# A change to a kernel

A Trainium2 kernel in raw Bass. Each change is traced through the code before it is run; then its result is given, and at the end why.

## The inputs

From the reference program:

~~~python
kernel_name = 'mk_audio_tower_d1_tok_audfeat512_r4_8d91f5'
~~~

The reference program's inputs, by name, type and shape:

~~~text
x: float32 [64, 196, 96]
L0_tok_kv_w: float32 [1152, 96]
L0_tok_kv_g: float32 [1152]
L0_tok_kv_b: float32 [1152]
L0_tok_kv_m: float32 [1152]
L0_tok_kv_v: float32 [1152]
L0_tok_q_w: float32 [384, 96]
L0_tok_q_g: float32 [384]
L0_tok_q_b: float32 [384]
L0_tok_q_m: float32 [384]
L0_tok_q_v: float32 [384]
L0_tok_proj_w: float32 [128, 768]
L0_tok_proj_g: float32 [128]
L0_tok_proj_b: float32 [128]
L0_tok_proj_m: float32 [128]
L0_tok_proj_v: float32 [128]
L0_tok_attention_biases: float32 [12, 196]
L0_tok_bias_idxs: int32 [49, 196]
L0_attn_W_Q: float32 [128, 128]
L0_attn_W_K: float32 [128, 128]
L0_attn_W_V: float32 [128, 128]
L0_attn_W_G: float32 [128, 128]
L0_attn_W_O: float32 [128, 128]
L0_attn_gn_weight: float32 [128]
L0_attn_gn_bias: float32 [128]
L0_ffn_gate_w: float32 [128, 16]
L0_ffn_w1: float32 [16, 128, 512]
L0_ffn_b1: float32 [16, 512]
L0_ffn_w2: float32 [16, 512, 128]
L0_ffn_b2: float32 [16, 128]
L0_ffn_sw1: float32 [128, 512]
L0_ffn_sb1: float32 [512]
L0_ffn_sw2: float32 [512, 128]
L0_ffn_sb2: float32 [128]
~~~

## The kernel

This version passes the check below. Parts that the changes do not touch are left out, as marked.

~~~python
import math
from contextlib import ExitStack
import numpy as np
import concourse.bass as bass
from concourse import mybir
F32 = mybir.dt.float32
BF16 = mybir.dt.bfloat16
I32 = mybir.dt.int32
ALU = mybir.AluOpType
ACT = mybir.ActivationFunctionType
AX = mybir.AxisListType
ds = bass.ds
B, RES, STRIDE = 64, 14, 2
N = RES * RES
# ... lines 15 to 22 left out
CH = 5
CR = -(-ROWS // CH)
D = 128
T2 = 2 * NQ
NP = B // 2
T = B * NQ
EPS = 1e-5
RH, RD = 8, 16
TG = 4
NG = NP // TG
# ... lines 33 to 44 left out
def chunk_rows(c):
    return min(CR, ROWS - c * CR)
def build(nc, d, out):
    with ExitStack() as ctx:
        tok_scope = ExitStack()
        scope = [ctx]
        def sb(name, shape, dt=F32):
            return scope[0].enter_context(nc.sbuf_tensor(name, shape, dt))
# ... lines 53 to 69 left out
        same_expert = sb("same_expert", [128, 128])
        before = sb("before", [128, 128])
        iota_slot = sb("iota_slot", [T2, SB_])
        tok_col = sb("tok_col", [T2, 1])
# ... lines 74 to 79 stand in the diff
        q_w = sb("q_w", [KD, H, C])
        k_w = sb("k_w", [KD, H, C])
        par_qk = sb("par_qk", [KD, 4, 2 * H])
        s_qk = sb("s_qk", [KD, 2, 2 * H])
# ... lines 84 to 102 left out
        bias_neg = sb("bias_neg", [CR, CH, N])
        bias_low = sb("bias_low", [CR, 2, CH, N])
# ... lines 105 to 107 left out
        probs = sb("probs", [CR, 2, CH, N])
        neg_max = sb("neg_max", [CR, 2, CH])
# ... lines 110 to 117 left out
        tok_scope.close()
        scope[0] = ctx
        hn_t = sb("hn_t", [D, T])
        hn_g = [sb(f"hn_g{p}", [D, GT]) for p in range(2)]
# ... lines 122 to 133 stand in the diff
        scope[0] = ret_scope
        ln_t = sb("ln_t", [D, GT])
        k_t = sb("k_t", [D, GT])
        v_sb = sb("v_sb", [T2, TG, D])
        gate_all = sb("gate_all", [T2, NP, D])
# ... lines 139 to 177 left out
        b1 = [sb(f"b1{p}", [128, HC]) for p in range(RING)]
        b2 = [sb(f"b2{p}", [TH, D]) for p in range(RING)]
        ehid = [sb(f"ehid{p}", [128, HC, CAP]) for p in range(2)]
        y = [[sb(f"y{p}{s}", [TH, D]) for s in range(2)] for p in range(RING)]
# ... lines 182 to 196 stand in the diff
        out_sent = [sem(f"out_sent{p}") for p in range(2)]
        tok_in = [sem(f"tok_in{p}") for p in range(RING)]
        ew_in = [sem(f"ew_in{p}") for p in range(RING)]
        out_rows = out.rearrange("(i p) c -> p i c", p=T2)
        const_in = sem("const_in")
        par_in, wts_in = sem("par_in"), sem("wts_in")
        bias_back = sem("bias_back")
# ... lines 204 to 209 left out
        bank_read, parts_done = sem("bank_read"), sem("parts_done")
# ... lines 211 to 223 left out
        h_ready, h_copied = sem("h_ready"), sem("h_copied")
        dve_waited, pool_waited = sem("dve_waited"), sem("pool_waited")
        idx_flat = d["idx"].rearrange("q k -> (q k)")
        W7 = 7 * N
        def row_of_h(g):
            return h_all[:, g, :]
        with nc.Block() as block:
            @block.sync
            def _(sp):
# ... lines 233 to 242 left out
                def load_x(i, p):
                    sp.dma_start(x_t[p][0:C, :], d["x_t"][:, ds(i * 2 * N, 2 * N)]).then_inc(x_in[p], 16)
                    sp.dma_start(x_n[p][:, :, 0:C],
                                 d["x"][ds(i * 2, 2)].rearrange("b (s p) c -> p (b s) c", s=2)).then_inc(x_in[p], 16)
                load_x(0, 0)
                load_x(1, 1)
                for k in range(2, 9):
                    sp.wait_ge(bias_copied, k - 1)
                    for part in range(3):
                        sp.dma_start(bias_d[part, :, (k - 2) * W7:(k - 1) * W7],
                                     bias_out[32 * part:32 * part + H, k % 2, :]).then_inc(bias_stored[k % 2], 16)
                sp.wait_ge(bias_stored[0], 4 * 48)
                sp.wait_ge(bias_stored[1], 3 * 48)
                for part, o in ((0, bias_neg[:]), (1, bias_low[:, 0]), (2, bias_low[:, 1])):
                    flat = bias_d[part].rearrange("h (q k) -> (h q) k", k=N)
                    sp.dma_start(o[:, 0:CH - 1, :], flat[0:(CH - 1) * CR].rearrange("(c p) k -> p c k", p=CR)).then_inc(bias_back, 16)
                    sp.dma_start(o[0:chunk_rows(CH - 1), CH - 1, :], flat[(CH - 1) * CR:ROWS]).then_inc(bias_back, 16)
                for o, n in ((w_q, "w_q"), (w_k, "w_k"), (w_vg, "w_vg"), (w_o, "w_o"), (head_mask, "head_mask"), (decay, "decay"),
                             (gate_w, "gate_w"), (sw1, "sw1"), (sw2, "sw2"), (sb1, "sb1"), (same_expert, "same_expert"),
                             (before, "before"), (iota_slot, "iota_slot"), (tok_col, "tok_col"), (tile_num, "tile_num"), (diag, "diag")):
                    sp.dma_start(o[:], d[n]).then_inc(wts2_in, 16)
                for o, n in ((gn_w, "gn_w"), (gn_b, "gn_b"), (sb2, "sb2")):
                    sp.dma_start(o[:], d[n].partition_broadcast(T2)).then_inc(wts2_in, 16)
                with sp.Fori(1, NP // 2) as j:
                    for p in range(2):
                        sp.wait_ge(o_ready, 2 * (2 * j + p) - 2)
# ... lines 269 to 274 stand in the diff
                    sp.dma_start(w1[p][:], d["w1"][ds(e, 1)].rearrange("e d h -> (e d) h")).then_inc(ew_in[p], 16)
                    sp.dma_start(w2[p][:], d["w2"][ds(e, 1)].rearrange("e k c n -> (e k) c n")).then_inc(ew_in[p], 16)
                    sp.dma_start(b1[p][:], d["b1"][ds(e, 1)].rearrange("e k c -> (e k) c")).then_inc(ew_in[p], 16)
                    sp.dma_start(b2[p][:], d["b2"][ds(e, 1)].rearrange("e n -> (e n)").partition_broadcast(TH)).then_inc(ew_in[p], 16)
                for e in range(RING):
                    load_expert(e, e)
                with sp.Fori(0, NG // 2) as j:
                    for p in range(2):
                        sp.wait_ge(out_ready, 2 * j + p + 1)
                        sp.dma_start(out_rows[:, ds((2 * j + p) * TG, TG), :], out_g[p][:]).then_inc(out_sent[p], 16)
# ... lines 285 to 289 left out
                with sp.Fori(1, E // RING) as j:
# ... lines 291 to 295 left out
            def _(pool):
# ... lines 297 to 304 left out
                pool.wait_ge(h_copied, NP)
                pool.wait_ge(wts2_in, WTS2)
# ... lines 307 to 315 left out
                def gate_input(g):
                    pool.wait_ge(gn_ready, g + 1)
                    nc.gpsimd.tensor_tensor(ret_n[:], ret_n[:], gn_w[:].unsqueeze(1).to_broadcast([T2, TG, D]), ALU.mult).then_inc(pool_step, 1)
                    pool.wait_ge(pool_step, 2 * g + 1)
                    nc.gpsimd.tensor_tensor(ret_n[:], ret_n[:], gn_b[:].unsqueeze(1).to_broadcast([T2, TG, D]), ALU.add).then_inc(pool_step, 1)
                    pool.wait_ge(pool_step, 2 * g + 2)
                    zg = gate_all[:, ds(TG * g, TG), :]
                    nc.gpsimd.tensor_tensor(zg, ret_n[:], zg, ALU.add).then_inc(z_done, 1)
                for u in range(TG):
                    decay_b(0, u, first=True)
                with pool.Fori(1, NG) as g:
# ... lines 327 to 330 left out
                    decay_b(g, 3)
                    gate_input(g - 1)
                squares(NG - 1)
# ... lines 334 to 341 stand in the diff
                    nc.gpsimd.tensor_tensor(out_g[p][:], out_g[p][:], h_all[:, ds(TG * g, TG), :], ALU.add).then_inc(out_ready, 1)
                pool.wait_ge(sb2_added, 1)
                with pool.Fori(0, NG // 2) as j:
# ... lines 345 to 360 left out
                def before_scattered(e):
                    if not (isinstance(e, int) and e == 0):
                        pool.wait_ge(scattered, 32 * e)
                def scatter(e, p):
                    pool.wait_ge(y_done, 2 * e + 2)
                    pool.sem_inc(pool_waited, 1)
                    for s in range(2):
                        nc.gpsimd.indirect_dma_start(out=out, out_offset=bass.IndirectOffsetOnAxis(ap=idx_to[p][:, s:s + 1], axis=0),
                                                     in_=y[p][s][:], in_offset=None, compute_op=ALU.add).then_inc(scattered, 16)
# ... lines 370 to 375 left out
                with pool.Fori(1, E // RING - 1) as j:
# ... lines 377 to 383 left out
            def _(act):
# ... lines 385 to 387 left out
                for k in range(7):
                    if k >= 2:
                        act.wait_ge(bias_stored[k % 2], 48 * (k // 2))
                    for n in range(4):
                        act.wait_ge(bias_mm, 4 * k + n + 1)
                        last = nc.scalar.mul(bias_out[:, k % 2, n * 343:(n + 1) * 343], s_bank[n % 2][0:96, 0:343], -1.0)
                        last.then_inc(bank_read, 1)
                    act.wait_ge(bank_read, 4 * (k + 1))
                    act.sem_inc(bias_copied, 1)
                def exps(k, kp):
                    for c in range(CH):
                        m = chunk_rows(c)
                        act.wait_ge(ttr_done, CH * k + c + 1)
                        nc.scalar.activation(probs[0:m, kp, c, :], probs[0:m, kp, c, :], ACT.Exp,
                                             bias=neg_max[0:m, kp, c:c + 1], scale=-1.0).then_inc(exp_done, 1)
                def copy_px(k, b, banks):
                    for a in range(2):
                        act.wait_ge(px_ready, 2 * k + a + 1)
                        nc.scalar.copy(px_t[:, a * 6:(a + 1) * 6, b * NQ:(b + 1) * NQ],
                                       m_bank[banks[a]][0:CA, 0:6 * NQ].rearrange("p (h q) -> p h q", h=6)).then_inc(px_copied, 1)
                def copy_at(i):
                    for a in range(2):
                        act.wait_ge(at_ready, 2 * i + a + 1)
                        nc.scalar.copy(a_t[:, 3 * a:3 * a + 3, :],
                                       m_bank[1 + a][:, 0:3 * T2].rearrange("p (c t) -> p c t", c=3)).then_inc(at_copied, 1)
# ... lines 413 to 415 left out
                def body(i, first=False, last=False):
                    exps(2 * i + 1, 1)
                    if not first:
                        relu(i - 1)
                    copy_px(2 * i, 0, (0, 1))
                    if not last:
                        exps(2 * i + 2, 0)
                    copy_px(2 * i + 1, 1, (0, 2))
                    if not first:
                        copy_at(i - 1)
                exps(0, 0)
                body(0, first=True)
                with act.Fori(1, NP - 1) as i:
# ... lines 429 to 439 stand in the diff
                    if not (first and u < 1):
                        act.wait_ge(sb_done, k)
                    nc.scalar.copy(sc_tmp[:], bank[6][0:T2, 0:GT].rearrange("p (h t) -> p h t", h=TG)).then_inc(sb_copied, 1)
                def copy_lt(g):
                    act.wait_ge(lt_ready, g + 1)
                    nc.scalar.copy(ln_t[:], bank[0][:, 0:GT]).then_inc(lt_copied, 1)
                def copy_k(g):
                    act.wait_ge(k_ready, g + 1)
                    nc.scalar.copy(k_t[:], bank[2][:, 0:GT]).then_inc(k_copied, 1)
                def copy_vg(g):
                    for a in range(2):
                        act.wait_ge(vg_ready, 2 * g + a + 1)
                        vg = bank[3 + a][0:T2, :].rearrange("p (u v) -> p u v", u=2)
                        nc.scalar.copy(v_sb[:, 2 * a:2 * a + 2, :], vg[:, :, 0:D])
                        nc.scalar.copy(gate_all[:, ds(TG * g + 2 * a, 2), :], vg[:, :, D:2 * D]).then_inc(vg_copied, 1)
                def copy_ret(g, first=False):
# ... lines 456 to 458 left out
                    nc.scalar.copy(ret[:], bank[7][0:T2, :].rearrange("p (h r) -> p h r", r=RD)).then_inc(ret_copied, 1)
                def root_gn(g):
                    act.wait_ge(gvar_ready, g + 1)
                    nc.scalar.activation(gstd[:], gstd[:], ACT.Sqrt).then_inc(gstd_ready, 1)
                def retention(g, first=False, last=False):
# ... lines 464 to 466 left out
                    if not last:
                        root_ln(g + 1)
                    scores_b(g, 3)
                    if not last:
                        copy_lt(g + 1)
                    if not first:
                        root_gn(g - 1)
                    copy_ret(g, first)
# ... lines 475 to 481 stand in the diff
                retention(0, first=True)
# ... lines 483 to 489 stand in the diff
                def copy_zt(g, p, first=False):
                    act.wait_ge(zt_ready, g + 1)
                    if not first:
                        act.wait_ge(wo_ready, g - 1)
# ... lines 494 to 502 stand in the diff
                        silu(2 * j + p + 2, p)
                copy_zt(NG - 2, 0)
                copy_zt(NG - 1, 1)
                act.wait_ge(l_var, 1)
                nc.scalar.activation(rstd_all[:], rstd_all[:], ACT.Sqrt).then_inc(l_std, 1)
                def copy_hnt(g, p, first=False):
                    act.wait_ge(hnt_ready, g + 1)
                    if not first:
# ... lines 511 to 516 stand in the diff
                copy_hnt(0, 0, True)
                copy_hnt(1, 1, True)
                take_logits(0, 0)
                with act.Fori(1, NG // 2) as j:
# ... lines 521 to 524 left out
                act.wait_ge(lx_ready, 1)
                nc.scalar.activation(logit[:], logit[:], ACT.Exp).then_inc(le_ready, 1)
                def gelu_shared(g, p, first=False):
                    for c in range(HC):
                        act.wait_ge(sh_ready, HC * g + c + 1)
                        if c == 0 and not first:
                            act.wait_ge(shy_ready, g - 1)
                        nc.scalar.activation(hid[p][:, c, :], bank[c][:, 0:GT], ACT.Gelu_apprx_tanh, bias=sb1[:, c:c + 1]).then_inc(sh_gelu, 1)
                def take_shared(g, p, first=False):
                    act.wait_ge(shy_ready, g + 1)
                    if not first:
                        act.wait_ge(out_sent[p], 16 * ((g - p) // 2) if isinstance(g, int) else 8 * (g - p))
                    nc.scalar.copy(out_g[p][:], bank[5 + 2 * p][0:T2, :].rearrange("p (u c) -> p u c", u=TG)).then_inc(shy_taken, 1)
# ... lines 538 to 540 left out
                with act.Fori(1, NG // 2) as j:
# ... lines 542 to 551 left out
                def copy_tt(e, p):
                    act.wait_ge(tt_ready, e + 1)
                    nc.scalar.copy(tok_t[p][:], bank[0][:, 0:CAP]).then_inc(tt_copied, 1)
# ... lines 555 to 560 left out
                with act.Fori(0, E // RING - 1) as j:
# ... lines 562 to 569 left out
            def _(dve):
# ... lines 571 to 587 left out
                nc.vector.memset(bias_parts[:], 0.0).then_inc(parts_done, 1)
                dve.wait_ge(parts_done, 1)
                nc.vector.tensor_copy(bias_parts[:, :, 0, 0:H], bias_cols[:]).then_inc(parts_done, 1)
                dve.wait_ge(parts_done, 2)
                nc.vector.tensor_tensor(bias_rest[:], bias_cols[:], bias_parts[:, :, 0, 0:H], ALU.subtract).then_inc(parts_done, 1)
                dve.wait_ge(parts_done, 3)
                nc.vector.tensor_copy(bias_parts[:, :, 1, 0:H], bias_rest[:]).then_inc(parts_done, 1)
                dve.wait_ge(parts_done, 4)
                nc.vector.tensor_tensor(bias_rest[:], bias_rest[:], bias_parts[:, :, 1, 0:H], ALU.subtract).then_inc(parts_done, 1)
                dve.wait_ge(parts_done, 5)
                nc.vector.tensor_copy(bias_parts[:, :, 2, 0:H], bias_rest[:]).then_inc(parts_done, 1)
# ... lines 599 to 641 left out
                def add_bias(k, kp, first=False, chunks=range(CH)):
                    if not first and 0 in chunks:
                        dve.wait_ge(t_ready, 3 * k - 3)
                    for c in chunks:
                        m = chunk_rows(c)
                        if c % 2 == 0:
                            dve.wait_ge(s_ready, 3 * k + c // 2 + 1)
                            dve.sem_inc(dve_waited, 1)
                        ins = nc.vector.tensor_tensor_reduce(
                            out=probs[0:m, kp, c, :], in0=s_bank[c // 2][0:m, (c % 2) * N:(c % 2 + 1) * N],
                            in1=bias_neg[0:m, c, :], scale=1.0, scalar=3.0e38, op0=ALU.add, op1=ALU.min,
                            accum_out=neg_max[0:m, kp, c:c + 1])
                        ins.then_inc(ttr_done, 1)
# ... lines 655 to 660 left out
                def copy_g(i, g):
                    if True:
                        dve.wait_ge(g_ready, 3 * i + g + 1)
                        nc.vector.tensor_copy(g_t[:, :, 4 * g * NQ:4 * (g + 1) * NQ].rearrange("p b (h q) -> p h b q", h=4),
                                              m_bank[g][0:CA, 0:4 * T2].rearrange("p (h b q) -> p h b q", h=4, b=2)).then_inc(g_copied, 1)
# ... lines 666 to 675 left out
                def take_h(i):
                    dve.wait_ge(h_ready, i + 1)
                    nc.vector.tensor_tensor(row_of_h(i), m_bank[2][0:T2, 0:D], proj_shift[:], ALU.add).then_inc(h_copied, 1)
                def hard_swish(i, first=False):
                    dve.wait_ge(u_ready, i + 1)
                    if not first:
                        dve.wait_ge(at_ready, 2 * i)
                    nc.vector.scalar_tensor_tensor(out=o_a[:], in0=o_u[:], scalar=6.0, in1=o_sb[:], op0=ALU.min, op1=ALU.mult).then_inc(a_ready, 1)
                def body(i, first=False, second=False, last=False):
                    add_bias(2 * i + 1, 1, first=first)
                    copy_pt(2 * i, 0, 0)
                    copy_pt(2 * i, 0, 1)
                    if not last:
                        copy_g(i + 1, 0)
                        copy_g(i + 1, 1)
                    copy_pt(2 * i, 0, 2)
                    if not last:
                        copy_g(i + 1, 2)
                    for t in range(2):
                        copy_pt(2 * i + 1, 1, t)
                    if not last:
                        add_bias(2 * i + 2, 0, chunks=range(0, 2))
                    copy_pt(2 * i + 1, 1, 2)
                    if not last:
                        add_bias(2 * i + 2, 0, chunks=range(2, CH))
                    if not first:
                        hard_swish(i - 1, first=second)
# ... lines 703 to 725 stand in the diff
                    for u in range(TG):
                        nc.vector.bn_stats(stats[:, u, :], h_all[:, ds(TG * g + u, 1), :].rearrange("p a c -> p (a c)")).then_inc(ln_step, 1)
                    dve.wait_ge(ln_step, LN1 * g + TG)
                    dve.sem_inc(dve_waited, 1)
                    for u in range(TG):
                        nc.vector.bn_aggr(mean_var[:, u, :], stats[:, u, :]).then_inc(ln_step, 1)
                    dve.wait_ge(ln_step, LN1 * g + 2 * TG)
                    nc.vector.tensor_scalar_add(rstd[:], mean_var[:, :, 1], EPS).then_inc(var_ready, 1)
                def normalise(g, first=False):
                    dve.wait_ge(std_ready, g + 1)
                    nc.vector.reciprocal(rstd[:], rstd[:]).then_inc(ln_step, 1)
                    dve.wait_ge(ln_step, LN1 * g + LN1)
                    if not first:
                        dve.wait_ge(lt_ready, g)
                    for u in range(TG):
# ... lines 741 to 746 stand in the diff
                    dve.wait_ge(gn_step, GN1 * g + 1)
                    nc.vector.tensor_scalar(gmean[:], gmean[:], 1.0 / RD, None, ALU.mult).then_inc(gn_step, 1)
                    dve.wait_ge(gn_step, GN1 * g + 2)
                    nc.vector.tensor_tensor(ret_c[:], ret[:], gmean[:].unsqueeze(2).to_broadcast([T2, TG * RH, RD]), ALU.subtract).then_inc(c_ready, 1)
                def group_norm_b(g):
                    dve.wait_ge(sq_ready, g + 1)
                    nc.vector.tensor_reduce(gstd[:], ret_sq[:], AX.X, ALU.add).then_inc(gn_step, 1)
                    dve.wait_ge(gn_step, GN1 * g + 3)
                    nc.vector.tensor_scalar(gstd[:], gstd[:], 1.0 / RD, EPS, ALU.mult, ALU.add).then_inc(gvar_ready, 1)
                def group_norm_c(g, first=False):
                    dve.wait_ge(gstd_ready, g + 1)
                    nc.vector.reciprocal(gstd[:], gstd[:]).then_inc(gn_step, 1)
                    dve.wait_ge(gn_step, GN1 * g + 4)
                    if not first:
                        dve.wait_ge(z_done, g)
                    nc.vector.tensor_tensor(ret_n[:].rearrange("p u (h r) -> p (u h) r", h=RH), ret_c[:],
                                            gstd[:].unsqueeze(2).to_broadcast([T2, TG * RH, RD]), ALU.mult).then_inc(gn_ready, 1)
# ... lines 764 to 778 left out
                def retention(g, first=False, second=False, last=False):
# ... lines 780 to 786 left out
                    if not last:
                        moments(g + 1)
                    decay_a(g, 3)
                    if not last:
                        normalise(g + 1)
                    if not first:
                        group_norm_b(g - 1)
                        group_norm_c(g - 1, second)
# ... lines 795 to 802 stand in the diff
                retention(1, second=True)
                with dve.Fori(2, NG - 1) as g:
                    retention(g)
# ... lines 806 to 837 stand in the diff
                nc.vector.reciprocal(rstd_all[:], rstd_all[:]).then_inc(stats_done, 1)
                dve.wait_ge(stats_done, NG + 1)
# ... lines 840 to 845 stand in the diff
                                                      mean_all[:, ds(TG * g + u, 1)], rstd_all[:, ds(TG * g + u, 1)], ALU.subtract, ALU.mult)
                    ins.then_inc(hn_ready, 1)
                second_norm(0, 0, True)
                second_norm(1, 1, True)
                with dve.Fori(1, NG // 2) as j:
# ... lines 851 to 858 left out
                dve.wait_ge(lg_done, NG)
                then(nc.vector.tensor_reduce(lmax[:], logit[:], AX.X, ALU.max))
                nc.vector.tensor_tensor(logit[:], logit[:], lmax[:].unsqueeze(2).to_broadcast([T2, NP, E]), ALU.subtract).then_inc(lx_ready, 1)
                dve.wait_ge(le_ready, 1)
# ... lines 863 to 868 stand in the diff
                                      rows[:, :, D:ROW].rearrange("p (c j) e -> p c j e", j=TG)).then_inc(pr_ready, 1)
                nc.vector.memset(thr[:], 0)
                for k in range(1, 4):
                    nc.vector.memset(digit[:, 0, k - 1:k], k << 28)
                    nc.vector.memset(digit[:, 1, k - 1:k], (k ^ (k - 1)) << 28)
                dve.wait_ge(xp_ready, 1)
# ... lines 875 to 877 left out
                def search(q, base):
                    nc.vector.tensor_tensor(cand[:], thr[:].to_broadcast([128, 3]), digit[:, 0, :], ALU.bitwise_or).then_inc(step, 1)
                    dve.wait_ge(step, base + 1)
                    for k, hits in enumerate((above, equal, sel)):
                        ins = nc.vector.tensor_scalar(hits[:], xp[:], cand[:, k:k + 1].bitcast(F32), None, ALU.is_ge, ALU.add, accum_out=cnt[:, k:k + 1])
# ... lines 883 to 896 left out
                with dve.Fori(1, NG - 1) as g:
# ... lines 898 to 902 left out
                nc.vector.tensor_scalar(above[:], xp[:], t_f, None, ALU.is_gt, ALU.add, accum_out=col[:, 0:1])
                then(nc.vector.tensor_scalar(equal[:], xp[:], t_f, None, ALU.is_equal))
                then(nc.vector.tensor_tensor_scan(scan_e[:], equal[:], equal[:], 0.0, ALU.add, ALU.bypass))
                nc.vector.tensor_copy(col[:, 1:2], scan_e[:, GT - 1:GT]).then_inc(col_ready, 1)
                dve.wait_ge(off_ready, 1)
                then(nc.vector.tensor_scalar(col[:, 2:3], bank[6][:, 8:9], -1.0, float(CAP), ALU.mult, ALU.add))
                then(nc.vector.tensor_tensor(col[:, 2:3], col[:, 2:3], bank[6][:, 16:17], ALU.subtract))
                then(nc.vector.scalar_tensor_tensor(out=sel[:], in0=scan_e[:], scalar=col[:, 2:3], in1=equal[:], op0=ALU.is_le, op1=ALU.mult))
                then(nc.vector.tensor_tensor(sel[:], sel[:], above[:], ALU.add))
                then(nc.vector.tensor_tensor_scan(scan_s[:], sel[:], sel[:], 0.0, ALU.add, ALU.bypass))
                nc.vector.tensor_copy(col[:, 3:4], scan_s[:, GT - 1:GT]).then_inc(col_ready, 1)
                dve.wait_ge(off_ready, 2)
                then(nc.vector.tensor_scalar(col[:, 2:3], bank[6][:, 24:25], -256.0, None, ALU.add))
                nc.vector.scalar_tensor_tensor(out=scan_e[:], in0=scan_s[:], scalar=col[:, 2:3], in1=sel[:], op0=ALU.add, op1=ALU.mult).then_inc(slot_ready, 1)
                dve.wait_ge(slot_taken, 1)
                then(nc.vector.tensor_scalar(slot[:], bank[4][0:T2, :].rearrange("p (j m) -> p j m", j=TG), 255.0, None, ALU.add))
# ... lines 919 to 937 left out
                for g in range(2):
                    lt = list_t[:, g].rearrange("p e b -> p (e b)")
                    then(nc.vector.tensor_tensor(lt, bank[2 * g][0:EG * SA, 0:128], lt, ALU.add))
                then(nc.vector.tensor_tensor(list_t[:], list_t[:], diag[:].unsqueeze(1).to_broadcast([EG * SA, 2, EG, SB_]), ALU.mult))
                nc.vector.tensor_reduce(list_s[:], list_t[:].rearrange("p g e b -> p g b e"), AX.X, ALU.add).then_inc(list_done, 1)
# ... lines 943 to 945 left out
                def copy_idx(o, e):
                    for s in range(2):
                        ins = nc.vector.tensor_copy(o[:, s:s + 1], idx_all[:, ds(e + E * s, 1)])
# ... lines 949 to 951 left out
                def take_y(e, p, first=False, last=False):
                    dve.wait_ge(ey_ready, e + 1)
                    dve.wait_ge(ew_in[p], 64 * (e // RING + 1) if isinstance(e, int) else 16 * (e - p) + 64)
# ... lines 955 to 957 left out
                    for s in range(2):
                        nc.vector.tensor_tensor(y[p][s][:], bank[3][0:TH, s * D:(s + 1) * D], b2[p][:], ALU.add).then_inc(ey_taken, 1)
                    for s in range(2):
# ... lines 961 to 963 left out
                        nc.vector.tensor_scalar(y[p][s][:], y[p][s][:], tok[p][s][:, ds(D + e, 1)], None, ALU.mult).then_inc(y_done, 1)
# ... lines 965 to 972 left out
            def _(pe):
# ... lines 974 to 989 left out
                pe.wait_ge(parts_done, 6)
# ... lines 991 to 1012 left out
                def g_product(i, g, p, first=False):
                    if g == 0:
                        pe.wait_ge(x_in[p], 32 * (i // 2 + 1) if isinstance(i, int) else 16 * (i - p) + 32)
# ... lines 1016 to 1021 left out
                    elif not (isinstance(i, int) and i == 2):
                        pe.wait_ge(h_copied, i - 2)
# ... lines 1024 to 1028 left out
                def s_product(k, b, p, first=False, chunks=range(CH)):
                    for c in chunks:
                        m = chunk_rows(c)
                        if c % 2 == 0 and not first:
                            pe.wait_ge(ttr_done, CH * (k - 1) + min(c + 2, CH))
# ... lines 1034 to 1037 left out
                def turn_probs(k, kp, f0, first=False, groups=range(3)):
                    for t in groups:
                        pe.wait_ge(exp_done, CH * k + min(2 * t + 2, CH))
# ... lines 1041 to 1075 left out
                def body(i, p, first=False, last=False):
                    s_product(2 * i + 1, 1, p)
                    turn_probs(2 * i, 0, 0, first=first, groups=range(0, 2))
                    if not last:
                        g_product(i + 1, 0, 1 - p)
                        g_product(i + 1, 1, 1 - p)
                    turn_probs(2 * i, 0, 0, groups=range(2, 3))
                    if not last:
                        g_product(i + 1, 2, 1 - p)
                    def before_px0(a):
                        if not last:
                            pe.wait_ge(g_copied, 3 * (i + 1) + 1 + a)
                        else:
                            pe.wait_ge(o_read, 2 * i - 1 + a)
                    px_product(2 * i, 0, p, (0, 1), before_px0)
                    turn_probs(2 * i + 1, 1, 3, groups=range(0, 2))
                    if not last:
                        pe.wait_ge(g_copied, 3 * (i + 1) + 3)
                        s_product(2 * i + 2, 0, 1 - p, chunks=range(0, 2))
                    turn_probs(2 * i + 1, 1, 3, groups=range(2, 3))
                    if not last:
                        s_product(2 * i + 2, 0, 1 - p, chunks=range(2, CH))
                    def before_px1(a):
                        if a == 0:
                            pe.wait_ge(px_copied, 4 * i + 1)
                        elif last:
                            pe.wait_ge(h_copied, i - 1)
                    px_product(2 * i + 1, 1, p, (0, 2), before_px1)
                    if not first:
                        pe.wait_ge(px_copied, 4 * i + 2)
                        turn_a(i - 1, 0)
                    o_product(i, 0, first)
                    if not first:
                        pe.wait_ge(px_copied, 4 * i + 4)
                        turn_a(i - 1, 1)
                    o_product(i, 1, first)
                    if not first:
                        project(i - 1)
# ... lines 1114 to 1126 left out
                pe.wait_ge(o_read, 2 * NP)
                pe.wait_ge(h_copied, NP - 1)
# ... lines 1129 to 1131 left out
                pe.wait_ge(wts2_in, WTS2)
                pe.wait_ge(h_copied, NP)
# ... lines 1134 to 1193 left out
                def turn_z(g, p, first=False):
                    pe.wait_ge(zs_ready, g + 1)
                    if not first:
                        pe.wait_ge(zt_copied, g)
                    for u in range(TG):
                        ins = nc.tensor.transpose(bank[0][:, u * T2:(u + 1) * T2], z[p][:, u, :], ident[0:T2, 0:T2])
                    ins.then_inc(zt_ready, 1)
                def out_projection(g, p, first=False):
                    pe.wait_ge(zt_copied, g + 1)
                    if not first:
                        pe.wait_ge(h2_done, g - 1)
                    for u in range(TG):
                        ins = nc.tensor.matmul(bank[1 + 2 * p][0:T2, u * D:(u + 1) * D], z_t[p][:, u * T2:(u + 1) * T2], w_o[:], start=True, stop=True)
                    ins.then_inc(wo_ready, 1)
# ... lines 1208 to 1219 left out
                def turn_hn(g, p, first=False):
                    pe.wait_ge(hn_ready, g + 1)
                    if not first:
                        pe.wait_ge(hnt_copied, g - 1)
                    for u in range(TG):
                        ins = nc.tensor.transpose(bank[2 * p][:, u * T2:(u + 1) * T2], hn[p][:, u, :], ident[0:T2, 0:T2])
                    ins.then_inc(hnt_ready, 1)
                def gate(g, p, first=False):
                    pe.wait_ge(hng_copied, g + 1)
                    if first:
                        pe.wait_ge(h2_done, NG)
                    else:
                        pe.wait_ge(lg_done, g - 1)
                    for u in range(TG):
                        ins = nc.tensor.matmul(bank[1 + 2 * p][0:T2, u * E:(u + 1) * E], hn_g[p][:, u * T2:(u + 1) * T2], gate_w[:], start=True, stop=True)
                    ins.then_inc(lg_ready, 1)
# ... lines 1236 to 1247 left out
                pe.wait_ge(pr_ready, 2)
# ... lines 1249 to 1251 left out
                ins.then_inc(xp_ready, 1)
                def shared(g, p, first=False, last=False):
# ... lines 1254 to 1256 left out
                    for c in range(HC):
                        if not first:
                            pe.wait_ge(sh_gelu, HC * (g - 1) + c + 1)
                        nc.tensor.matmul(bank[c][:, 0:GT], sw1[:, c * 128:(c + 1) * 128], hn_t[:, ds(GT * g, GT)], start=True, stop=True).then_inc(sh_ready, 1)
                    total(0)
                    pe.wait_ge(sh_gelu, HC * g + HC)
                    if not first:
                        pe.wait_ge(shy_taken, g)
# ... lines 1265 to 1270 left out
                    ins.then_inc(shy_ready, 1)
                pe.wait_ge(xp_ready, 1)
# ... lines 1273 to 1288 left out
                pe.wait_ge(sh_gelu, HC * NG)
# ... lines 1290 to 1305 left out
                def turn_tok(e, p):
                    pe.wait_ge(tok_in[p], 32 * (e // RING + 1) if isinstance(e, int) else (32 // RING) * (e - p) + 32)
# ... lines 1308 to 1310 left out
                def hidden(e, p, first=False):
                    pe.wait_ge(ew_in[p], 64 * (e // RING + 1) if isinstance(e, int) else 16 * (e - p) + 64)
# ... lines 1313 to 1347 left out
WTS2 = 19 * 16
# ... lines 1349 to 1352 left out
    return sum(chunk_rows(c) for c in range(2 * t, min(2 * t + 2, CH)))
# ... lines 1354 to 1413 left out
~~~

## The check

Each version is built for the chip and then run in the instruction-level simulator with its race detector on. The run must end, and the outputs must be finite and agree with the reference within bounds. A version can fail by a data race, a semaphore race, a deadlock, NaN or inf, wrong values, a read of memory that it has not written, or a refusal by the build. The simulator fills memory that was never written with NaN and refuses most reads of bytes that still belong to an earlier tile.

## Change 1, to the kernel above

~~~diff
--- before.py
+++ after.py
@@ -74,6 +74,10 @@
         tile_num = sb("tile_num", [T2, TG, EC])
         diag = sb("diag", [EG * SA, EG, SB_])
         h_all = sb("h_all", [T2, NP, D])
+        stats = sb("stats", [T2, TG, 6])
+        mean_var = sb("mean_var", [T2, TG, 2])
+        rstd = sb("rstd", [T2, TG])
+        ln = sb("ln", [T2, TG, D])
         scope[0] = tok_scope
         iota_off = sb("iota_off", [HALF, 2])
         bias_cols = sb("bias_cols", [HALF, 2, H])
@@ -122,12 +126,8 @@
         rows = sb("rows", [T2, NP, ROW])
         logit = sb("logit", [T2, NP, E])
         lmax, lsum = sb("lmax", [T2, NP]), sb("lsum", [T2, NP])
-        stats = sb("stats", [T2, TG, 6])
-        mean_var = sb("mean_var", [T2, TG, 2])
-        rstd = sb("rstd", [T2, TG])
-        ln = sb("ln", [T2, TG, D])
         stats2 = sb("stats2", [T2, TG, 6])
-        mean_var2 = sb("mean_var2", [T2, TG, 2])
+        mean_var2 = [sb(f"mean_var2{p}", [T2, TG, 2]) for p in range(2)]
         mean_all, rstd_all = sb("mean_all", [T2, NP]), sb("rstd_all", [T2, NP])
         hn = [sb(f"hn{p}", [T2, TG, D]) for p in range(2)]
         ret_scope = ExitStack()
@@ -182,15 +182,15 @@
         small_in, wts2_in = sem("small_in"), sem("wts2_in")
         names = ("step ln_step gn_step stat_step var_ready std_ready ln_ready lt_ready lt_copied q_ready k_ready k_copied vg_ready vg_copied qm_made "
                  "sa_ready sb_ready sb_copied sa_done sb_done pv_ready ret_copied c_ready sq_ready gvar_ready gstd_ready gn_ready "
-                 "pool_step z_done zs_ready zt_ready zt_copied wo_ready h2_done stats_done sb2_added l_var l_std hn_ready hnt_ready hnt_copied hng_copied "
-                 "rows_copied lg_ready lg_done lx_ready le_ready pr_ready xp_ready xp_copied sh_ready sh_gelu shy_ready shy_taken out_ready "
+                 "pool_step z_done zs_ready zt_ready zt_copied wo_ready h2_done stats_done aggr_done sb2_added l_var l_std hn_ready hnt_ready hnt_copied hng_copied "
+                 "rows_copied late_rows_copied lg_ready lg_done lx_ready le_ready pr_ready xp_ready xp_copied sh_ready sh_gelu shy_ready shy_taken out_ready "
                  "cnt_ready tot_ready col_ready off_ready slot_ready slot_taken hot_ready made_a made_b slots_split place_ready tile_even tile_odd list_ready list_done lr_ready lr_done "
                  "table_out list_out list_in idx_copied tt_ready tt_copied eh_ready eh_gelu ey_ready ey_taken y_done "
                  "scattered").split()
         (step, ln_step, gn_step, stat_step, var_ready, std_ready, ln_ready, lt_ready, lt_copied, q_ready, k_ready, k_copied, vg_ready, vg_copied, qm_made,
          sa_ready, sb_ready, sb_copied, sa_done, sb_done, pv_ready, ret_copied, c_ready, sq_ready, gvar_ready, gstd_ready, gn_ready,
-         pool_step, z_done, zs_ready, zt_ready, zt_copied, wo_ready, h2_done, stats_done, sb2_added, l_var, l_std, hn_ready, hnt_ready, hnt_copied, hng_copied,
-         rows_copied, lg_ready, lg_done, lx_ready, le_ready, pr_ready, xp_ready, xp_copied, sh_ready, sh_gelu, shy_ready, shy_taken, out_ready,
+         pool_step, z_done, zs_ready, zt_ready, zt_copied, wo_ready, h2_done, stats_done, aggr_done, sb2_added, l_var, l_std, hn_ready, hnt_ready, hnt_copied, hng_copied,
+         rows_copied, late_rows_copied, lg_ready, lg_done, lx_ready, le_ready, pr_ready, xp_ready, xp_copied, sh_ready, sh_gelu, shy_ready, shy_taken, out_ready,
          cnt_ready, tot_ready, col_ready, off_ready, slot_ready, slot_taken, hot_ready, made_a, made_b, slots_split, place_ready, tile_even, tile_odd, list_ready, list_done, lr_ready, lr_done,
          table_out, list_out, list_in, idx_copied, tt_ready, tt_copied, eh_ready, eh_gelu, ey_ready, ey_taken, y_done,
          scattered) = (sem(n) for n in names)
@@ -269,6 +269,7 @@
                         load_x(2 * j + p, p)
                 sp.wait_ge(h_copied, NP)
                 sp.wait_ge(rows_copied, NG)
+                sp.wait_ge(late_rows_copied, NG)
                 sp.wait_ge(pr_ready, 1)
                 sp.dma_start(prob_rows.rearrange("(i p) c -> p i c", p=T2), rows[:, :, :]).then_inc(table_out, 16)
                 def load_expert(e, p):
@@ -334,8 +335,15 @@
                 gate_input(NG - 1)
                 with pool.Fori(0, NG // 2) as j:
                     for p in range(2):
+                        g = 2 * j + p
+                        pool.wait_ge(aggr_done, g + 1)
+                        pool.sem_inc(pool_waited, 1)
+                        nc.gpsimd.tensor_copy(mean_all[:, ds(TG * g, TG)], mean_var2[p][:, :, 0])
+                        nc.gpsimd.tensor_scalar(rstd_all[:, ds(TG * g, TG)], mean_var2[p][:, :, 1], EPS, None, ALU.add).then_inc(stats_done, 1)
+                with pool.Fori(0, NG // 2) as j:
+                    for p in range(2):
                         pool.wait_ge(hn_ready, 2 * j + p + 1)
-                        nc.gpsimd.tensor_copy(rows[:, ds(TG * (2 * j + p), TG), 0:D], hn[p][:]).then_inc(rows_copied, 1)
+                        nc.gpsimd.tensor_copy(rows[:, ds(TG * (2 * j + p), TG // 2), 0:D], hn[p][:, 0:TG // 2]).then_inc(rows_copied, 1)
                 nc.gpsimd.tensor_tensor(h_all[:], h_all[:], sb2[:].unsqueeze(1).to_broadcast([T2, NP, D]), ALU.add).then_inc(sb2_added, 1)
                 def add_residual(g, p):
                     pool.wait_ge(shy_taken, g + 1)
@@ -429,11 +437,12 @@
                     body(i)
                 body(NP - 1, last=True)
                 relu(NP - 1)
-                copy_at(NP - 1)
-                act.wait_ge(h_copied, NP)
                 def root_ln(n):
                     act.wait_ge(var_ready, n + 1)
                     nc.scalar.activation(rstd[:], rstd[:], ACT.Sqrt).then_inc(std_ready, 1)
+                root_ln(0)
+                copy_at(NP - 1)
+                act.wait_ge(h_copied, NP)
                 def scores_b(g, u, first=False):
                     k = TG * g + u
                     act.wait_ge(sb_ready, k + 1)
@@ -475,7 +484,6 @@
                     if not last:
                         copy_k(g + 1)
                         copy_vg(g + 1)
-                root_ln(0)
                 copy_lt(0)
                 copy_k(0)
                 copy_vg(0)
@@ -483,7 +491,6 @@
                 with act.Fori(1, NG - 1) as g:
                     retention(g)
                 retention(NG - 1, last=True)
-                root_gn(NG - 1)
                 def silu(g, p):
                     act.wait_ge(z_done, g + 1)
                     nc.scalar.activation(z[p][:], gate_all[:, ds(TG * g, TG), :], ACT.Silu).then_inc(zs_ready, 1)
@@ -494,9 +501,11 @@
                     nc.scalar.copy(z_t[p][:], bank[0][:, 0:GT]).then_inc(zt_copied, 1)
                 silu(0, 0)
                 silu(1, 1)
-                for g in range(2):
-                    copy_zt(g, g, first=True)
-                    silu(g + 2, g)
+                copy_zt(0, 0, first=True)
+                copy_zt(1, 1, first=True)
+                root_gn(NG - 1)
+                silu(2, 0)
+                silu(3, 1)
                 with act.Fori(1, NG // 2 - 1) as j:
                     for p in range(2):
                         copy_zt(2 * j + p, p)
@@ -511,6 +520,7 @@
                         act.wait_ge(lg_ready, g - 1)
                     nc.scalar.copy(hn_g[p][:], bank[2 * p][:, 0:GT]).then_inc(hng_copied, 1)
                     nc.scalar.copy(hn_t[:, ds(GT * g, GT)], bank[2 * p][:, 0:GT]).then_inc(hnt_copied, 1)
+                    nc.scalar.copy(rows[:, ds(TG * g + TG // 2, TG // 2), 0:D], hn[p][:, TG // 2:TG]).then_inc(late_rows_copied, 1)
                 def take_logits(g, p):
                     act.wait_ge(lg_ready, g + 1)
                     nc.scalar.copy(logit[:, ds(TG * g, TG), :], bank[1 + 2 * p][0:T2, 0:TG * E].rearrange("p (u e) -> p u e", u=TG)).then_inc(lg_done, 1)
@@ -703,23 +713,6 @@
                     take_o(i, first=first)
                     if not first:
                         take_h(i - 1)
-                for g in range(3):
-                    copy_g(0, g)
-                dve.wait_ge(bias_back, 96)
-                for part in range(2):
-                    nc.vector.tensor_tensor(bias_neg[:, 0:CH - 1], bias_neg[:, 0:CH - 1], bias_low[:, part, 0:CH - 1], ALU.add).then_inc(parts_done, 1)
-                    m = chunk_rows(CH - 1)
-                    nc.vector.tensor_tensor(bias_neg[0:m, CH - 1], bias_neg[0:m, CH - 1], bias_low[0:m, part, CH - 1], ALU.add).then_inc(parts_done, 1)
-                    dve.wait_ge(parts_done, 6 + 2 * (part + 1))
-                add_bias(0, 0, first=True)
-                body(0, first=True)
-                body(1, second=True)
-                with dve.Fori(2, NP - 1) as i:
-                    body(i)
-                body(NP - 1, last=True)
-                hard_swish(NP - 1)
-                take_h(NP - 1)
-                dve.wait_ge(wts2_in, WTS2)
                 LN1 = 2 * TG + 1
                 GN1 = 4
                 def moments(g):
@@ -741,6 +734,27 @@
                         ins = nc.vector.tensor_scalar(ln[:, u, :], h_all[:, ds(TG * g + u, 1), :].rearrange("p a c -> p (a c)"),
                                                       mean_var[:, u, 0:1], rstd[:, u:u + 1], ALU.subtract, ALU.mult)
                     ins.then_inc(ln_ready, 1)
+                for g in range(3):
+                    copy_g(0, g)
+                dve.wait_ge(bias_back, 96)
+                for part in range(2):
+                    nc.vector.tensor_tensor(bias_neg[:, 0:CH - 1], bias_neg[:, 0:CH - 1], bias_low[:, part, 0:CH - 1], ALU.add).then_inc(parts_done, 1)
+                    m = chunk_rows(CH - 1)
+                    nc.vector.tensor_tensor(bias_neg[0:m, CH - 1], bias_neg[0:m, CH - 1], bias_low[0:m, part, CH - 1], ALU.add).then_inc(parts_done, 1)
+                    dve.wait_ge(parts_done, 6 + 2 * (part + 1))
+                add_bias(0, 0, first=True)
+                body(0, first=True)
+                body(1, second=True)
+                with dve.Fori(2, NP - 1) as i:
+                    body(i)
+                dve.wait_ge(h_copied, TG)
+                dve.sem_inc(dve_waited, 1)
+                moments(0)
+                body(NP - 1, last=True)
+                hard_swish(NP - 1)
+                normalise(0, first=True)
+                take_h(NP - 1)
+                dve.wait_ge(wts2_in, WTS2)
                 def group_norm_a(g):
                     dve.wait_ge(ret_copied, g + 1)
                     nc.vector.tensor_reduce(gmean[:], ret[:], AX.X, ALU.add).then_inc(gn_step, 1)
@@ -795,8 +809,6 @@
                     if not last:
                         spread_q(g + 1, 0)
                         spread_q(g + 1, 1)
-                moments(0)
-                normalise(0, first=True)
                 spread_q(0, 0, first=True)
                 spread_q(0, 1, first=True)
                 retention(0, first=True)
@@ -806,32 +818,36 @@
                 retention(NG - 1, last=True)
                 group_norm_a(NG - 1)
                 group_norm_b(NG - 1)
-                group_norm_c(NG - 1)
-                STAT = 2 * TG
+                STAT = TG
                 def residual(g, p):
                     dve.wait_ge(wo_ready, g + 1)
                     hg = h_all[:, ds(TG * g, TG), :]
                     nc.vector.tensor_tensor(hg, bank[1 + 2 * p][0:T2, :].rearrange("p (u c) -> p u c", u=TG), hg, ALU.add).then_inc(h2_done, 1)
-                def moments2(g):
+                def moments2(g, p, first=False):
                     dve.wait_ge(h2_done, g + 1)
+                    if not (isinstance(g, int) and g < 2):
+                        dve.wait_ge(stats_done, g - 1)
                     dve.sem_inc(dve_waited, 1)
                     for u in range(TG):
                         nc.vector.bn_stats(stats2[:, u, :], h_all[:, ds(TG * g + u, 1), :].rearrange("p a c -> p (a c)")).then_inc(stat_step, 1)
                     dve.wait_ge(stat_step, STAT * g + TG)
                     dve.sem_inc(dve_waited, 1)
                     for u in range(TG):
-                        nc.vector.bn_aggr(mean_var2[:, u, :], stats2[:, u, :]).then_inc(stat_step, 1)
-                    dve.wait_ge(stat_step, STAT * g + 2 * TG)
-                    nc.vector.tensor_copy(mean_all[:, ds(TG * g, TG)], mean_var2[:, :, 0])
-                    nc.vector.tensor_scalar_add(rstd_all[:, ds(TG * g, TG)], mean_var2[:, :, 1], EPS).then_inc(stats_done, 1)
+                        ins = nc.vector.bn_aggr(mean_var2[p][:, u, :], stats2[:, u, :])
+                    ins.then_inc(aggr_done, 1)
                 residual(0, 0)
                 residual(1, 1)
-                moments2(0)
-                with dve.Fori(1, NG // 2) as j:
+                group_norm_c(NG - 1)
+                moments2(0, 0)
+                residual(2, 0)
+                moments2(1, 1)
+                residual(3, 1)
+                moments2(2, 0)
+                with dve.Fori(2, NG // 2) as j:
                     for p in range(2):
                         residual(2 * j + p, p)
-                        moments2(2 * j + p - 1)
-                moments2(NG - 1)
+                        moments2(2 * j + p - 1, 1 - p)
+                moments2(NG - 1, 1)
                 dve.wait_ge(stats_done, NG)
                 dve.sem_inc(l_var, 1)
                 dve.wait_ge(l_std, 1)
@@ -840,6 +856,7 @@
                 def second_norm(g, p, first=False):
                     if not first:
                         dve.wait_ge(rows_copied, g - 1)
+                        dve.wait_ge(late_rows_copied, g - 1)
                         dve.wait_ge(hnt_ready, g - 1)
                     for u in range(TG):
                         ins = nc.vector.tensor_scalar(hn[p][:, u, :], h_all[:, ds(TG * g + u, 1), :].rearrange("p a c -> p (a c)"),
@@ -863,6 +880,7 @@
                 then(nc.vector.tensor_reduce(lsum[:], logit[:], AX.X, ALU.add))
                 then(nc.vector.reciprocal(lsum[:], lsum[:]))
                 dve.wait_ge(rows_copied, NG)
+                dve.wait_ge(late_rows_copied, NG)
                 nc.vector.tensor_tensor(rows[:, :, D:ROW], logit[:], lsum[:].unsqueeze(2).to_broadcast([T2, NP, E]), ALU.mult).then_inc(pr_ready, 1)
                 dve.wait_ge(pr_ready, 1)
                 nc.vector.tensor_copy(prob_j[:].rearrange("p j (e c) -> p c j e", e=E),
~~~

### Trace

1. The diff, in order.
- `stats`, `mean_var`, `rstd`, `ln` move into the lasting scope before `tok_scope`; `mean_var2` becomes a pair.
- New semaphores `aggr_done`, `late_rows_copied`; SP gains one wait.
- Pool gains a loop filling `mean_all`/`rstd_all`; its `rows` copy halves to `TG // 2` tokens.
- ACT: `root_ln(0)` before `copy_at(NP-1)`; `root_gn(NG-1)` after two `copy_zt`; a `rows` copy in `copy_hnt`.
- DVE: `moments(0)`/`normalise(0)` enter the tail of the attention phase; `group_norm_c(NG-1)` follows `residual(1)`; `moments2` is rewritten; waits on `late_rows_copied` are added.

2. Allocation. The four tiles are made while `scope[0]` is still `ctx`, so `ln` (4·128·4 = 2048 B) and 144 B of others no longer share bytes with attention buffers. That matters because they are now written before attention ends. The attention-phase peak grows about 2.2 KB; its total cannot be formed because most declarations are left out. The later phases gain only 32 B. Later tiles shift over the closed scope, but the visible first writers there wait on `h_copied` NP (ACT, Pool, SP) or, on DVE, come after `take_h(NP-1)`.

3. Does `moments(0)` read finished rows? NP = 32, TG = 4. After `body(30)` DVE has issued `take_h` 0..29. `dve.wait_ge(h_copied, TG)` asks for 4, which only `take_h` raises, in DVE order, so h_all[:,0:4] is written. `ln_step` reaches 4, then 8, then `var_ready` 1. `normalise(0)` adds 1 and waits for 9 = LN1. Counts for g ≥ 1 are unchanged.

4. Can that knot the engines? ACT: `relu(31)`, `root_ln(0)` (needs `var_ready` 1, raised before DVE's last body), `copy_at(31)`. DVE: last body, `hard_swish(31)`, `normalise(0)` (needs `std_ready` 1), `take_h(31)`. ACT reaches `root_ln` once `relu(31)` is served, and that comes from PE work fed by DVE's last body. PE's final transposes need `a_ready`, raised before `normalise`. No edge turns back. `ln` has no earlier PE reader, so `first=True` is sound. `moments` reads nothing loaded under `wts2_in`, so running before that wait is harmless.

5. `root_gn(NG-1)` used to stand before `silu(0)`, so every later PE write followed `gvar_ready` 8. What does removing it expose? `turn_z(0)` writes bank 0, whose reader `copy_lt(7)` is earlier on ACT than `silu(0)`. `out_projection` writes banks 1 and 3. Bank 3 is read by `copy_vg`, earlier on ACT. The reader of the q bank is `spread_q` on DVE, whose body is left out. `copy_ret(7)` is also ahead of `silu(0)`, and the names `sa_done`/`qm_made` suggest PE took DVE's results before that product, but those waits are not printed. The group-norm steps still outstanding touch only SBUF. No printed pair is left unordered.

6. Tail order, deadlock question. DVE: `group_norm_b(7)` raises `gvar_ready` 8, then `residual(0)`, `residual(1)`, `group_norm_c(7)`. `silu(0)`, `silu(1)` need `z_done` 2, available from Pool. If PE's hidden order puts `turn_z(2)` before `out_projection(1)`, `residual(1)` needs `silu(2)`, behind `root_gn(7)`. That needs only `gvar_ready` 8, already raised, and `silu(2)`, `silu(3)` need `z_done` 3 and 4. No cycle under either order. `group_norm_c(7)` waits `gstd_ready` 8 and `z_done` 7, which Pool supplies without `gn_ready` 8. Only `silu(7)` needs `z_done` 8, far later.

7. Reuse of `z`: `silu(2, 0)` follows `copy_zt(0)`, which waited `zt_ready` 1, so PE has read z[0]. `silu(3, 1)` follows `copy_zt(1)` likewise.

8. `moments2` trips. Explicit g = 0, 1, 2; loop j=2 gives 3 (slot 1), 4 (slot 0); j=3 gives 5, 6; then 7 (slot 1). Residuals run 0..7 once each, always before their statistics. `stat_step` gains TG per group, so `STAT * g + TG` is 4, 8, … 32: right, since `bn_aggr` no longer raises it. `aggr_done` is g+1 after the group's last aggregate.

9. Slot reuse: group g rewrites mean_var2[g%2], read by Pool for g-2. The wait `stats_done >= g - 1` means Pool finished groups 0..g-2. For g=2 it is 1; for g=7 it is 6. Groups 0 and 1 skip it on fresh slots.

10. `stats2` has one copy, and the wait after `bn_aggr` is gone. `bn_stats` of group 2 overwrites bytes that `bn_aggr` of group 1 reads, with `residual(3)` between. Is that a race? Both are DVE instructions, and this is a write after a read. The Trainium skill's VectorE page says the next op does not start until the pipe empties, and warns that this does not make a read after write safe. The read after write here, `bn_stats` to `bn_aggr`, still has its `stat_step` wait. The aggregates have consumed their input before the later write. The checker's treatment of such a pair is not printed; it is the residual risk.

11. Pool's new loop follows `gate_input(7)`, whose `gn_ready` 8 comes from `group_norm_c(7)`, before `moments2(0)`. No cycle. Operands are SBUF fp32 and the arithmetic is an immediate add, so Pool's lack of PSUM access is not touched. Only the second op increments. Per the Trainium skill's GPSIMD page, each core handles its own partitions and takes the next instruction after its share, so completion of the second covers the copy. The two ops do not feed each other.

12. `stats_done` now has two incrementers. DVE's reciprocal raises it only after `wait_ge(stats_done, NG)` and the `l_std` round trip, so its 9 cannot be met early. ACT's Sqrt of `rstd_all` comes after `l_var`, after all Pool writes.

13. `rows` coverage: Pool writes tokens 4g, 4g+1 from hn[p][:,0:2]; ACT writes 4g+2, 4g+3 from hn[p][:,2:4]. All 32 slots are filled, with no overlap. ACT has waited `hnt_ready` g+1, which PE raised after `hn_ready` g+1. Reuse of hn[p] at g waits both counters at g-1. `second_norm(2)` needs 1 from `copy_hnt(0)`, which does not depend on it. The probability write and SP's store both wait for NG on the two counters. Pool's `sb2` add still follows `hn_ready` 8, and ACT's copy does not read h_all.

14. Weighing. Every changed count adds up, and no wait cycle was found. The riskiest access is the single `stats2` rewritten without a completion wait, closed by DVE order for a write after a read; next is the cross-engine `mean_var2[p]` reuse, closed by `dve.wait_ge(stats_done, g - 1)`. Unformed attention-phase space and hidden retention waits leave a small doubt. The forecast is a pass.

Verdict before the run: it passes the check (chance of passing: 84 in 100).

### Result

The version failed with a data race.

~~~text
RaceCondition: Single-core race (core 0)
WRITE(stats2) without proper synchronization with prior op READ(stats2) which is DVE instruction #1429, but this WRITE is only synchronized with DVE instructions through #1428.
Prior Instruction I-2197 : DVE BNStatsAggregate out=[dt.float32@mean_var20_set:[[8, 98], [1, 2]]] in=[dt.float32@stats2_set:[[24, 98], [1, 6]]] 
Current Instruction I-2205 : DVE BNStats out=[dt.float32@stats2_set:[[24, 98], [1, 6]]] in=[dt.float32@h_all_set+512:[[4096, 98], [1, 128]]]  update:S[stat_step]++1
~~~

## Trying a fix

Step 10 named this hazard and accepted it. Here group 0's `bn_aggr`, #1429, reads `stats2`; group 1's `bn_stats` (`h_all_set+512`, 4·128) writes it, synchronized through #1428 only. Waiting for `aggr_done` g before statistics g restores the completion wait for every later group.

~~~diff
--- before.py
+++ after.py
@@ -828,4 +828,6 @@
                     if not (isinstance(g, int) and g < 2):
                         dve.wait_ge(stats_done, g - 1)
+                    if not (isinstance(g, int) and g < 1):
+                        dve.wait_ge(aggr_done, g)
                     dve.sem_inc(dve_waited, 1)
                     for u in range(TG):
~~~

`aggr_done` reaches g after group g-1's last aggregate, so all four reads of `stats2` are finished before group g writes it. DVE itself raises that count earlier in its order, so no cycle arises; group 0 skips the wait. Space and other counts are unchanged. The remaining risk is a second race hidden by the first, above all around the banks reused by `out_projection` or the new `rows` copies. Chance of passing: 84 in 100.

The patched version passed the check.

The run confirms that the added wait on `aggr_done` closes the reported race and finds no deadlock; the patched version was not run on a chip. The patch cures the fault. It gives up only the start of group g's `bn_stats` before group g-1's last aggregate completes; `residual` still stands between, except before the last group. The wait could also stand directly after `ins.then_inc(aggr_done, 1)`, before that residual.

## Why change 1 failed

The rule comes from the message: queue order on DVE does not by itself count as synchronisation for this checker. A wait on the completion of the last aggregate does count for all four, as the passing patch shows. Before the change, `dve.wait_ge(stat_step, STAT * g + 2 * TG)` after the aggregates protected `stats2`.

On a chip, likely only the checker objects (not run). Three more aggregates and `residual(2, 0)` stand between the pair. The Trainium skill's PSUM page calls the VectorE queue strict FIFO, and its VectorE page measures staleness for read after write, gone with one intervening op.

The trace in hindsight. Step 10 found the place and closed it wrongly for this check. It assumed that DVE order suffices ("The aggregates have consumed their input before the later write") and called the checker's treatment a residual risk instead of following the pair through. It examined group 2 over group 1; the first pair is group 1 over group 0, with `residual(2, 0)` between.

Step 9 computed that `stats_done` covers groups up to g-2; applied to the one-copy `stats2`, that same number leaves group g-1 open. The diff doubled `mean_var2` but neither doubled `stats2` nor kept a completion wait for it.

Step 14 repeats the error with "closed by DVE order for a write after a read". The counts in steps 3, 8 and 9 hold.

To carry over. When a change drops a completion wait or lets a stage run one group ahead, check every scratch buffer of that stage, not only the doubled one. For each, compute which earlier group the remaining waits cover. For this checker, DVE queue order alone covers nothing, while a wait on the completion of the last read also covers the reads before it on DVE.
